# A change to a kernel

A Trainium2 kernel in Tile. Each change is traced through the code before it is run; then its result is given, and at the end why.

## The inputs

From the reference program:

~~~python
kernel_name = 'mk_recurrent_d1_jaxref_r4_19e06c'
def setup_inputs(seed: int=0):
    np.random.seed(seed)
    _w = jnp.asarray
    def _L0_attn_setup():
        import jax, jax.numpy as jnp
        import numpy as np
        EMBED_DIM = 256
        NUM_HEADS = 16
        CONTEXT = 250
        MAX_PERIOD = 10000.0
        HEAD_DIM = EMBED_DIM // NUM_HEADS
        def _apply_rope(q, k):
            B, H, T, D = q.shape
            ds = jnp.arange(D // 2, dtype=jnp.float32)
            freqs = jnp.exp(ds * (-np.log(MAX_PERIOD) * 2.0 / D))
            ts = jnp.arange(T, dtype=jnp.float32)
            ang = ts[:, None] * freqs[None, :]
            cos = jnp.cos(ang)
            sin = jnp.sin(ang)
            def rot(x):
                xr = x.reshape(B, H, T, D // 2, 2)
                xa, xb = (xr[..., 0], xr[..., 1])
                ya = xa * cos - xb * sin
                yb = xa * sin + xb * cos
                return jnp.stack([ya, yb], axis=-1).reshape(B, H, T, D)
            return (rot(q), rot(k))
        key = jax.random.key(seed)
        k1, k2, k3 = jax.random.split(key, 3)
        B, T = (2, 512)
        query = jax.random.normal(k1, (B, T, EMBED_DIM), jnp.float32)
        in_proj_w = jax.random.normal(k2, (3 * EMBED_DIM, EMBED_DIM), jnp.float32) * EMBED_DIM ** (-0.5)
        out_proj_w = jax.random.normal(k3, (EMBED_DIM, EMBED_DIM), jnp.float32) * EMBED_DIM ** (-0.5)
        return {'query': query, 'in_proj_w': in_proj_w, 'out_proj_w': out_proj_w}
    _L0_attn_in = _L0_attn_setup()
    def _L0_ffn_setup():
        import jax, jax.numpy as jnp
        import numpy as np
        import math
        D_IN = 256
        FEATURES = (1024, 1024, 256)
        BATCH, SEQ = (8, 512)
        def _conn_dense(kernel_bool, x):
            w = jnp.where(kernel_bool, jnp.float32(1.0), jnp.float32(-1.0))
            return x @ w
        key = jax.random.key(seed)
        kx, kk0, kk1, kk2 = jax.random.split(key, 4)
        x = jax.random.normal(kx, (BATCH, SEQ, D_IN), dtype=jnp.float32)
        k0 = jax.random.randint(kk0, (2 * D_IN, FEATURES[0]), 0, 2).astype(jnp.bool_)
        k1 = jax.random.randint(kk1, (FEATURES[0], FEATURES[1]), 0, 2).astype(jnp.bool_)
        k2 = jax.random.randint(kk2, (FEATURES[1], FEATURES[2]), 0, 2).astype(jnp.bool_)
        s0 = jnp.asarray(1.0 / math.sqrt(2 * D_IN), dtype=jnp.float32)
        s1 = jnp.asarray(1.0 / math.sqrt(FEATURES[0]), dtype=jnp.float32)
        s2 = jnp.asarray(1.0 / math.sqrt(FEATURES[1]), dtype=jnp.float32)
        return {'x': x, 'k0': k0, 'k1': k1, 'k2': k2, 's0': s0, 's1': s1, 's2': s2}
    _L0_ffn_in = _L0_ffn_setup()
    _d = {'L0_attn_query': _L0_attn_in['query'], 'L0_attn_in_proj_w': _L0_attn_in['in_proj_w'], 'L0_attn_out_proj_w': _L0_attn_in['out_proj_w'], 'L0_ffn_k0': _L0_ffn_in['k0'], 'L0_ffn_k1': _L0_ffn_in['k1'], 'L0_ffn_k2': _L0_ffn_in['k2'], 'L0_ffn_s0': _L0_ffn_in['s0'], 'L0_ffn_s1': _L0_ffn_in['s1'], 'L0_ffn_s2': _L0_ffn_in['s2']}
    _x0 = _d['L0_attn_query']
    _d['L0_attn_query'] = jax.random.normal(jax.random.fold_in(jax.random.key(seed), 1), (8, 512, 256), dtype=_x0.dtype)
    del _x0
    return _d
~~~

## The kernel

This version passes the check below.

~~~python
from contextlib import ExitStack
import concourse.bass as bass
import concourse.tile as tile
from concourse import mybir
from concourse.bass import ds, ts
from concourse.masks import make_identity
from concourse._compat import with_exitstack
F32 = mybir.dt.float32
U8 = mybir.dt.uint8
AF = mybir.ActivationFunctionType
ALU = mybir.AluOpType
HEADS = 16
CONTEXT = 250
MAX_PERIOD = 10000.0
EPS = 1e-5
MASKED = -1e30
@with_exitstack
def tile_attention_times_gated_ffn(
    ctx: ExitStack,
    tc: tile.TileContext,
    x: bass.AP,
    w_qkv: bass.AP,
    w_o: bass.AP,
    k0: bass.AP,
    k1: bass.AP,
    k2: bass.AP,
    s0: bass.AP,
    s1: bass.AP,
    s2: bass.AP,
    rope: bass.AP,
    out: bass.AP,
):
    nc = tc.nc
    P = 128
    B, T, E = x.shape
    H = HEADS
    D = E // H
    NT = T // P
    EC = E // P
    F0, F1 = k0.shape[1], k1.shape[1]
    NF0, NF1 = F0 // P, F1 // P
    WIN = 3 * P
    assert CONTEXT <= 2 * P and D == 16 and EC == 2 and NT == 4
    const = ctx.enter_context(tc.tile_pool(name="const", bufs=1))
    xpool = ctx.enter_context(tc.tile_pool(name="xpool", bufs=3))
    seq = ctx.enter_context(tc.tile_pool(name="seq", bufs=2))
    once = ctx.enter_context(tc.tile_pool(name="once", bufs=1))
    work = ctx.enter_context(tc.tile_pool(name="work", bufs=2))
    small = ctx.enter_context(tc.tile_pool(name="small", bufs=6))
    PSUM = bass.MemoryType.PSUM
    ps_s = ctx.enter_context(tc.tile_pool(name="ps_s", bufs=2, space=PSUM))
    ps_t = ctx.enter_context(tc.tile_pool(name="ps_t", bufs=2, space=PSUM))
    ps_o = ctx.enter_context(tc.tile_pool(name="ps_o", bufs=2, space=PSUM))
    ps_m = ctx.enter_context(tc.tile_pool(name="ps_m", bufs=2, space=PSUM))
    xs = {}
    def load_x(b):
        xs[b] = xpool.tile([P, NT, E], F32, tag="x", name=f"x_{b}")
        nc.sync.dma_start(xs[b], x[b].rearrange("(t p) e -> p t e", p=P))
    load_x(0)
    wqkv_sb = const.tile([P, EC, 3 * E], F32, name="wqkv_sb")
    nc.scalar.dma_start(wqkv_sb, w_qkv.rearrange("(c p) f -> p c f", p=P))
    rope_sb = const.tile([P, 2, NT, D], F32, name="rope_sb")
    for i in range(2):
        nc.sync.dma_start(rope_sb[:, i], rope[i].rearrange("(t p) d -> p t d", p=P))
    s_sb = const.tile([P, 3], F32, name="s_sb")
    for i, s in enumerate((s0, s1, s2)):
        nc.sync.dma_start(s_sb[:, i : i + 1], s.partition_broadcast(P))
    wo_sb = const.tile([P, EC, E], F32, name="wo_sb")
    nc.scalar.dma_start(wo_sb, w_o.rearrange("(c p) f -> p c f", p=P))
    raw = ctx.enter_context(ExitStack())
    raw_pool = raw.enter_context(tc.tile_pool(name="raw", bufs=1))
    kb0 = raw_pool.tile([P, 2 * EC, F0], U8, name="kb0")
    nc.scalar.dma_start(kb0, k0.rearrange("(c p) f -> p c f", p=P))
    kb1 = raw_pool.tile([P, NF0, F1], U8, name="kb1")
    nc.scalar.dma_start(kb1, k1.rearrange("(c p) f -> p c f", p=P))
    kb2 = raw_pool.tile([P, NF1, E], U8, name="kb2")
    nc.scalar.dma_start(kb2, k2.rearrange("(c p) f -> p c f", p=P))
    load_x(1)
    ident = const.tile([P, P], F32, name="ident")
    make_identity(nc, ident)
    mask = const.tile([P, WIN], F32, name="mask")
    nc.gpsimd.memset(mask, 0.0)
    nc.gpsimd.affine_select(
        out=mask, in_=mask, compare_op=ALU.is_ge, fill=MASKED,
        base=2 * P, pattern=[[-1, WIN]], channel_multiplier=1,
    )
    nc.gpsimd.affine_select(
        out=mask, in_=mask, compare_op=ALU.is_ge, fill=MASKED,
        base=CONTEXT - 1 - 2 * P, pattern=[[1, WIN]], channel_multiplier=-1,
    )
    minus_half = const.tile([P, NT], F32, name="minus_half")
    nc.gpsimd.memset(minus_half, -0.5)
    q_pads, v_pads = [], []
    for i in range(2):
        qp = const.tile([P, 2, E], F32, name=f"q_pad{i}")
        nc.vector.memset(qp, 0.0)
        q_pads.append(qp)
        vp = const.tile([P, NT, H, 2 * D], F32, name=f"v_pad{i}")
        nc.gpsimd.memset(vp, 1.0)
        v_pads.append(vp)
    w0_sb = const.tile([P, EC, F0], F32, name="w0_sb")
    w1_sb = const.tile([P, NF0, F1], F32, name="w1_sb")
    w2_sb = const.tile([P, NF1, E], F32, name="w2_sb")
    scales = const.tile([P, 3], F32, name="scales")
    def make_weights():
        nc.vector.tensor_tensor(w0_sb, kb0[:, :EC, :], kb0[:, EC:, :], ALU.subtract)
        for c in range(NF0):
            nc.gpsimd.tensor_scalar(w1_sb[:, c], kb1[:, c], 2.0, -1.0, ALU.mult, ALU.add)
        nc.gpsimd.tensor_scalar(w2_sb, kb2, 2.0, -1.0, ALU.mult, ALU.add)
        for i, by in enumerate((4.0, 2.0, -1.0)):
            nc.vector.tensor_scalar(
                scales[:, i : i + 1], s_sb[:, i : i + 1], by, None, ALU.mult
            )
    def prepare(b):
        st = {
            "xnT": seq.tile([P, EC, T], F32, tag="xnT", name=f"xnT_{b}"),
            "qT": seq.tile([P, 2, EC, T], F32, tag="qT", name=f"qT_{b}"),
            "kT": seq.tile([P, EC, T], F32, tag="kT", name=f"kT_{b}"),
            "v": v_pads[b % 2],
        }
        mv = small.tile([P, NT, 2], F32, tag="mv", name=f"mv_{b}")
        rstd = small.tile([P, NT], F32, tag="rstd", name=f"rstd_{b}")
        def stats():
            for t in range(NT):
                bn = small.tile([P, 6], F32, tag="bn", name=f"bn_{b}_{t}")
                nc.vector.bn_stats(bn, xs[b][:, t, :])
                nc.vector.bn_aggr(mv[:, t, :], bn)
            nc.vector.tensor_scalar(rstd, mv[:, :, 1], EPS, None, ALU.add)
            nc.gpsimd.tensor_tensor(rstd, rstd, minus_half, ALU.pow)
        def norm(t):
            xn = work.tile([P, E], F32, tag="xn", name=f"xn_{b}_{t}")
            nc.vector.tensor_scalar(
                xn, xs[b][:, t, :], mv[:, t, 0:1], rstd[:, t : t + 1],
                ALU.subtract, ALU.mult,
            )
            pt = ps_m.tile([P, EC, P], F32, tag="mm", name=f"xnT_ps_{b}_{t}")
            for c in range(EC):
                nc.tensor.transpose(pt[:, c, :], xn[:, ts(c, P)], ident)
            nc.scalar.copy(st["xnT"][:, :, ts(t, P)], pt)
        def qkv(t):
            qk = ps_m.tile([P, 2 * H, D], F32, tag="mm", name=f"qk_{b}_{t}")
            v = ps_m.tile([P, H, D], F32, tag="mm", name=f"v_{b}_{t}")
            for po, cols in ((qk, slice(0, 2 * E)), (v, slice(2 * E, 3 * E))):
                for c in range(EC):
                    nc.tensor.matmul(
                        po.rearrange("p h d -> p (h d)"),
                        st["xnT"][:, c, ts(t, P)],
                        wqkv_sb[:, c, cols],
                        start=(c == 0),
                        stop=(c == EC - 1),
                    )
            nc.scalar.copy(st["v"][:, t, :, 0:D], v)
            cos = rope_sb[:, 0, t : t + 1, :].to_broadcast([P, 2 * H, D])
            sin = rope_sb[:, 1, t : t + 1, :].to_broadcast([P, 2 * H, D])
            by_cos = work.tile([P, 2 * H, D], F32, tag="by_cos", name=f"by_cos_{b}_{t}")
            by_sin = work.tile([P, 2 * H, D], F32, tag="by_sin", name=f"by_sin_{b}_{t}")
            nc.vector.tensor_tensor(by_cos, qk, cos, ALU.mult)
            for i in range(2):
                nc.vector.tensor_tensor(
                    by_sin[:, :, i::2], qk[:, :, 1 - i :: 2], sin[:, :, i::2], ALU.mult
                )
            qp = q_pads[t % 2]
            for par in range(2):
                a, s = (
                    z[:, :H].rearrange("p (j two) d -> p j two d", two=2)[:, :, par]
                    for z in (by_cos, by_sin)
                )
                o = qp[:, par].rearrange("p (j two d) -> p j two d", two=2, d=D)
                nc.gpsimd.tensor_tensor(o[:, :, par], a, s, ALU.add)
            k = work.tile([P, H, D], F32, tag="k", name=f"k_{b}_{t}")
            nc.gpsimd.tensor_tensor(k, by_cos[:, H:], by_sin[:, H:], ALU.add)
            st["rot", t] = qp, k.rearrange("p h d -> p (h d)")
        def turn(t):
            qp, k = st.pop(("rot", t))
            pq = ps_m.tile([P, 2, EC, P], F32, tag="mm", name=f"qT_ps_{b}_{t}")
            for par in range(2):
                for c in range(EC):
                    nc.tensor.transpose(pq[:, par, c, :], qp[:, par, ts(c, P)], ident)
            for par in range(2):
                nc.scalar.copy(st["qT"][:, par, :, ts(t, P)], pq[:, par])
            pk = ps_m.tile([P, EC, P], F32, tag="mm", name=f"kT_ps_{b}_{t}")
            for c in range(EC):
                nc.tensor.transpose(pk[:, c, :], k[:, ts(c, P)], ident)
            nc.vector.tensor_copy(st["kT"][:, :, ts(t, P)], pk)
        units = [stats, lambda: norm(0)]
        for t in range(NT):
            if t + 1 < NT:
                units.append(lambda t=t: (norm(t + 1), qkv(t)))
            else:
                units.append(lambda t=t: qkv(t))
            units.append(lambda t=t: turn(t))
        return st, units
    def ffn(b, st):
        h1 = hpool.tile([P, NF0, T], F32, tag="h1", name=f"h1_{b}")
        h2 = hpool.tile([P, NF1, T], F32, tag="h2", name=f"h2_{b}")
        def layer(dst, src, w, nc_in, scale, f):
            ph = ps_m.tile([P, T], F32, tag="mm", name=f"h_ps_{b}_{f}")
            for c in range(nc_in):
                nc.tensor.matmul(
                    ph, w[:, c, ts(f, P)], src[:, c, :],
                    start=(c == 0), stop=(c == nc_in - 1),
                )
            nc.scalar.activation(dst[:, f, :], ph, AF.Relu, scale=scale)
        def last(t):
            if t == 0:
                st["gate"] = once.tile([P, NT, E], F32, tag="gate", name=f"gate_{b}")
            gate = st["gate"]
            pz = ps_m.tile([P, E], F32, tag="mm", name=f"z_ps_{b}_{t}")
            for c in range(NF1):
                nc.tensor.matmul(
                    pz, h2[:, c, ts(t, P)], w2_sb[:, c, :],
                    start=(c == 0), stop=(c == NF1 - 1),
                )
            den = work.tile([P, E], F32, tag="den", name=f"den_{b}_{t}")
            nc.scalar.activation(den, pz, AF.Exp, scale=scales[:, 2:3])
            z = work.tile([P, E], F32, tag="z", name=f"z_{b}_{t}")
            nc.vector.tensor_scalar(z, pz, s_sb[:, 2:3], None, ALU.mult)
            nc.gpsimd.tensor_scalar(den, den, 1.0, None, ALU.add)
            nc.vector.reciprocal(den, den)
            nc.gpsimd.tensor_tensor(gate[:, t, :], z, den, ALU.mult)
        units = []
        for f in range(NF0):
            units.append(
                lambda f=f: layer(h1, st["xnT"], w0_sb, EC, scales[:, 0:1], f)
            )
        for f in range(NF1):
            units.append(lambda f=f: layer(h2, h1, w1_sb, NF0, scales[:, 1:2], f))
        for t in range(NT):
            units.append(lambda t=t: last(t))
        return units
    pairs = [
        (8 * c + 2 * r + par, 8 * c + 2 * (r + 1) + par)
        for c in range(EC)
        for par in range(2)
        for r in (0, 2)
    ]
    def scores(b, st, t, h):
        j0 = max(0, t - 2)
        n = (t + 1 - j0) * P
        par, c, r = h % 2, h // 8, 32 * (h % 8 // 2)
        sc = ps_s.tile([P, WIN], F32, tag="sc", name=f"sc_{b}_{t}_{h}")
        nc.tensor.matmul(
            sc[:, :n],
            st["qT"][r : r + 32, par, c, ts(t, P)],
            st["kT"][r : r + 32, c, ds(j0 * P, n)],
            start=True,
            stop=True,
        )
        neg = probs.tile([P, WIN], F32, tag="neg", name=f"neg_{b}_{t}_{h}")
        low = small.tile([P, 1], F32, tag="low", name=f"low_{b}_{t}_{h}")
        nc.vector.tensor_tensor_reduce(
            out=neg[:, :n], in0=sc[:, :n], in1=mask[:, WIN - n :],
            scale=-(D ** -0.5), scalar=3e38, op0=ALU.add, op1=ALU.min, accum_out=low,
        )
        p = probs.tile([P, WIN], F32, tag="p", name=f"p_{b}_{t}_{h}")
        nc.scalar.activation(p[:, :n], neg[:, :n], AF.Exp, bias=low, scale=-1.0)
        return p
    def values(b, st, t, h, p, po):
        j0 = max(0, t - 2)
        nk = t + 1 - j0
        pt = ps_t.tile([P, 3, P], F32, tag="pt", name=f"pt_{b}_{t}_{h}")
        for j in range(nk):
            nc.tensor.transpose(pt[:, j, :], p[:, ts(j, P)], ident)
        pT = probs.tile([P, 3, P], F32, tag="pT", name=f"pT_{b}_{t}_{h}")
        if h % 4 < 2:
            nc.vector.tensor_copy(pT[:, :nk], pt[:, :nk])
        else:
            nc.scalar.copy(pT[:, :nk], pt[:, :nk])
        i = h % 4
        def weighted():
            for j in range(nk):
                nc.tensor.matmul(
                    po[32 * i : 32 * i + 32, h // 4, :],
                    st["v"][:, j0 + j, h, :],
                    pT[:, j, :],
                    start=(j == 0),
                    stop=(j == nk - 1),
                )
        return weighted
    def finish(b, st, t, po):
        oT = work.tile([P, 4, P], F32, tag="oT", name=f"oT_{b}_{t}")
        nc.scalar.copy(oT, po)
        def normalise():
            pn = ps_m.tile([P, H, 2 * D], F32, tag="mm", name=f"o_ps_{b}_{t}")
            for k in range(4):
                nc.tensor.transpose(
                    pn[:, 4 * k : 4 * k + 4, :].rearrange("p h d -> p (h d)"),
                    oT[:, k, :],
                    ident,
                )
            rs = small.tile([P, H, 1], F32, tag="rs", name=f"rs_{b}_{t}")
            nc.vector.reciprocal(rs, pn[:, :, D : D + 1])
            o = work.tile([P, H, D], F32, tag="o", name=f"o_{b}_{t}")
            nc.vector.tensor_tensor(
                o, pn[:, :, 0:D], rs.to_broadcast([P, H, D]), ALU.mult
            )
            st["o", t] = o.rearrange("p h d -> p (h d)")
        def turn():
            o = st.pop(("o", t))
            pn = ps_m.tile([P, EC, P], F32, tag="mm", name=f"on_ps_{b}_{t}")
            for c in range(EC):
                nc.tensor.transpose(pn[:, c, :], o[:, ts(c, P)], ident)
            onT = work.tile([P, EC, P], F32, tag="onT", name=f"onT_{b}_{t}")
            nc.vector.tensor_copy(onT, pn)
            st["onT", t] = onT
        def project():
            onT = st.pop(("onT", t))
            if t == 0:
                st["att"] = once.tile([P, NT, E], F32, tag="att", name=f"att_{b}")
            pp = ps_m.tile([P, E], F32, tag="mm", name=f"att_ps_{b}_{t}")
            for c in range(EC):
                nc.tensor.matmul(
                    pp, onT[:, c, :], wo_sb[:, c, :],
                    start=(c == 0), stop=(c == EC - 1),
                )
            nc.scalar.copy(st["att"][:, t, :], pp)
        return [normalise, turn, project]
    def combine(b, st, t):
        att = st["att"][:, t, :]
        nc.vector.tensor_tensor(att, att, st["gate"][:, t, :], ALU.mult)
        nc.gpsimd.tensor_tensor(att, att, xs[b][:, t, :], ALU.add)
        nc.sync.dma_start(out[b, ts(t, P), :], att)
    st, units = prepare(0)
    for u in units[:2]:
        u()
    make_weights()
    raw.close()
    probs = ctx.enter_context(tc.tile_pool(name="probs", bufs=3))
    hpool = ctx.enter_context(tc.tile_pool(name="hpool", bufs=1))
    for u in units[2:]:
        u()
    late = []
    for b in range(B):
        if b + 2 < B:
            load_x(b + 2)
        fillers = ffn(b, st)
        nxt = None
        if b + 1 < B:
            nxt, ahead = prepare(b + 1)
            gap = len(fillers) / len(ahead)
            for i, u in enumerate(ahead):
                fillers.insert(int(i * gap) + i, u)
        steps = [(t, pr) for t in range(NT) for pr in pairs]
        every = len(fillers) / len(steps)
        done = 0
        pending = None
        po = None
        for n, (t, pr) in enumerate(steps + [(None, None)]):
            if t is not None:
                if pr is pairs[0]:
                    po_now = ps_o.tile([P, 4, P], F32, tag="po", name=f"po_{b}_{t}")
                cur = (t, pr, [scores(b, st, t, h) for h in pr], po_now)
            else:
                cur = None
            if pending is not None:
                pt_, ppr, ps, ppo = pending
                weighted = [
                    values(b, st, pt_, h, p, ppo) for h, p in zip(ppr, ps, strict=True)
                ]
            if late:
                late.pop(0)()
            while done < len(fillers) and done < (n + 1) * every:
                fillers[done]()
                done += 1
            if pending is not None:
                for w in weighted:
                    w()
                if ppr is pairs[-1]:
                    late += finish(b, st, pt_, ppo)
            pending = cur
        late += [
            lambda b=b, st=st: [combine(b, st, t) for t in range(NT)]
        ]
        st = nxt
    for u in late:
        u()
def _rope(t, d):
    import numpy as np
    i = np.arange(d // 2, dtype=np.float32)
    freqs = np.exp(i * np.float32(-np.log(MAX_PERIOD) * 2.0 / d)).astype(np.float32)
    ang = np.arange(t, dtype=np.float32)[:, None] * freqs[None, :]
    cos, sin = np.cos(ang), np.sin(ang)
    both = np.stack([cos, cos], -1), np.stack([-sin, sin], -1)
    return np.stack([z.reshape(t, d) for z in both]).astype(np.float32)
def kernel(**inputs):
    import numpy as np
    import concourse.bacc as bacc
    from concourse.bass_utils import run_bass_kernel_spmd
    given = {k: np.asarray(v) for k, v in inputs.items()}
    x = given["L0_attn_query"]
    B, T, E = x.shape
    laid_out = {
        "x": x,
        "w_qkv": given["L0_attn_in_proj_w"].T,
        "w_o": given["L0_attn_out_proj_w"].T,
        "k0": given["L0_ffn_k0"],
        "k1": given["L0_ffn_k1"],
        "k2": given["L0_ffn_k2"],
        "s0": given["L0_ffn_s0"].reshape(1),
        "s1": given["L0_ffn_s1"].reshape(1),
        "s2": given["L0_ffn_s2"].reshape(1),
        "rope": _rope(T, E // HEADS),
    }
    nc = bacc.Bacc("TRN2", target_bir_lowering=False, num_devices=1)
    arrays, args = {}, []
    for name, a in laid_out.items():
        a = np.ascontiguousarray(a)
        arrays[f"in_{name}_dram"] = a
        args.append(
            nc.dram_tensor(
                f"in_{name}_dram", a.shape, mybir.dt.from_np(a.dtype), kind="ExternalInput"
            ).ap()
        )
    args.append(nc.dram_tensor("out_dram", (B, T, E), F32, kind="ExternalOutput").ap())
    with tile.TileContext(nc) as tc:
        tile_attention_times_gated_ffn(tc, *args)
    r = run_bass_kernel_spmd(nc, [arrays], core_ids=[0])
    return r.results[0]["out_dram"]
~~~

## The check

Each version is built for the chip and then run in the instruction-level simulator with its race detector on. The run must end, and the outputs must be finite and agree with the reference within bounds. A version can fail by a data race, a semaphore race, a deadlock, NaN or inf, wrong values, a read of memory that it has not written, or a refusal by the build. The simulator fills memory that was never written with NaN and refuses most reads of bytes that still belong to an earlier tile. Tile gives a tile its slot at its first write; tiles of one tag take their slots in the order in which the code first writes them, while other ready work may be reordered; a deadlock over slots is found when the kernel is built.

## Change 1, to the kernel above

~~~diff
--- before.py
+++ after.py
@@ -6,6 +6,7 @@
 from concourse.masks import make_identity
 from concourse._compat import with_exitstack
 F32 = mybir.dt.float32
+F32R = mybir.dt.float32r
 U8 = mybir.dt.uint8
 AF = mybir.ActivationFunctionType
 ALU = mybir.AluOpType
@@ -98,22 +99,38 @@
         vp = const.tile([P, NT, H, 2 * D], F32, name=f"v_pad{i}")
         nc.gpsimd.memset(vp, 1.0)
         v_pads.append(vp)
-    w0_sb = const.tile([P, EC, F0], F32, name="w0_sb")
-    w1_sb = const.tile([P, NF0, F1], F32, name="w1_sb")
-    w2_sb = const.tile([P, NF1, E], F32, name="w2_sb")
-    scales = const.tile([P, 3], F32, name="scales")
+    w0_sb = const.tile([P, EC, F0], F32R, name="w0_sb")
+    w1_sb = const.tile([P, NF0, F1], F32R, name="w1_sb")
+    w2_sb = const.tile([P, NF1, E], F32R, name="w2_sb")
+    sgn = const.tile([P, 3], F32, name="sgn")
+    sgn2 = const.tile([P, 3], F32, name="sgn2")
+    sgnn = const.tile([P, 3], F32, name="sgnn")
+    scales = const.tile([P, 2], F32, name="scales")
     def make_weights():
-        nc.vector.tensor_tensor(w0_sb, kb0[:, :EC, :], kb0[:, EC:, :], ALU.subtract)
+        nc.vector.tensor_scalar(sgn2, s_sb, 0.0, None, ALU.is_gt)
+        nc.vector.tensor_scalar(sgnn, s_sb, 0.0, None, ALU.is_lt)
+        nc.vector.tensor_tensor(sgn, sgn2, sgnn, ALU.subtract)
+        nc.vector.tensor_scalar(sgn2, sgn, 2.0, None, ALU.mult)
+        nc.vector.tensor_scalar(sgnn, sgn, -1.0, None, ALU.mult)
+        w0_raw = raw_pool.tile([P, EC, F0], F32, name="w0_raw")
+        nc.vector.tensor_tensor(w0_raw, kb0[:, :EC, :], kb0[:, EC:, :], ALU.subtract)
+        nc.vector.tensor_scalar(w0_sb, w0_raw, sgn[:, 0:1], None, ALU.mult)
         for c in range(NF0):
-            nc.gpsimd.tensor_scalar(w1_sb[:, c], kb1[:, c], 2.0, -1.0, ALU.mult, ALU.add)
+            nc.gpsimd.tensor_scalar(
+                w1_sb[:, c], kb1[:, c], sgn2[:, 1:2], sgnn[:, 1:2], ALU.mult, ALU.add
+            )
         nc.gpsimd.tensor_scalar(w2_sb, kb2, 2.0, -1.0, ALU.mult, ALU.add)
-        for i, by in enumerate((4.0, 2.0, -1.0)):
-            nc.vector.tensor_scalar(
-                scales[:, i : i + 1], s_sb[:, i : i + 1], by, None, ALU.mult
-            )
+        mag = small.tile([P, 3], F32, name="mag")
+        nc.vector.tensor_tensor(mag, s_sb, sgn, ALU.mult)
+        nc.vector.tensor_scalar(
+            mag[:, 0:1], mag[:, 0:1], 8.0, mag[:, 1:2], ALU.mult, ALU.mult
+        )
+        nc.vector.tensor_tensor(scales[:, 0:1], mag[:, 0:1], s_sb[:, 2:3], ALU.mult)
+        nc.vector.tensor_scalar(scales[:, 1:2], scales[:, 0:1], -1.0, None, ALU.mult)
     def prepare(b):
         st = {
-            "xnT": seq.tile([P, EC, T], F32, tag="xnT", name=f"xnT_{b}"),
+            "xh": once.tile([P, EC, T], F32R, tag="xh", name=f"xh_{b}"),
+            "xl": once.tile([P, EC, T], F32R, tag="xl", name=f"xl_{b}"),
             "qT": seq.tile([P, 2, EC, T], F32, tag="qT", name=f"qT_{b}"),
             "kT": seq.tile([P, EC, T], F32, tag="kT", name=f"kT_{b}"),
             "v": v_pads[b % 2],
@@ -136,15 +153,23 @@
             pt = ps_m.tile([P, EC, P], F32, tag="mm", name=f"xnT_ps_{b}_{t}")
             for c in range(EC):
                 nc.tensor.transpose(pt[:, c, :], xn[:, ts(c, P)], ident)
-            nc.scalar.copy(st["xnT"][:, :, ts(t, P)], pt)
+            hi = st["xh"][:, :, ts(t, P)]
+            nc.scalar.copy(hi, pt)
+            xnT = work.tile([P, EC, P], F32, tag="xnT", name=f"xnT_{b}_{t}")
+            nc.vector.tensor_copy(xnT, pt)
+            st["xnT", t] = xnT
+            nc.vector.tensor_tensor(
+                st["xl"][:, :, ts(t, P)], pt, hi.bitcast(F32), ALU.subtract
+            )
         def qkv(t):
             qk = ps_m.tile([P, 2 * H, D], F32, tag="mm", name=f"qk_{b}_{t}")
             v = ps_m.tile([P, H, D], F32, tag="mm", name=f"v_{b}_{t}")
+            xnT = st.pop(("xnT", t))
             for po, cols in ((qk, slice(0, 2 * E)), (v, slice(2 * E, 3 * E))):
                 for c in range(EC):
                     nc.tensor.matmul(
                         po.rearrange("p h d -> p (h d)"),
-                        st["xnT"][:, c, ts(t, P)],
+                        xnT[:, c, :],
                         wqkv_sb[:, c, cols],
                         start=(c == 0),
                         stop=(c == EC - 1),
@@ -190,43 +215,64 @@
                 units.append(lambda t=t: qkv(t))
             units.append(lambda t=t: turn(t))
         return st, units
+    TH = T // 2
     def ffn(b, st):
-        h1 = hpool.tile([P, NF0, T], F32, tag="h1", name=f"h1_{b}")
-        h2 = hpool.tile([P, NF1, T], F32, tag="h2", name=f"h2_{b}")
-        def layer(dst, src, w, nc_in, scale, f):
-            ph = ps_m.tile([P, T], F32, tag="mm", name=f"h_ps_{b}_{f}")
+        hs = {}
+        def layer(name, src, w, nc_in, half, f):
+            if f == 0:
+                hs[name] = [
+                    hpool.tile(
+                        [P, NF0, TH], F32R, tag=f"{name}{p}", name=f"{name}{p}_{b}_{half}"
+                    )
+                    for p in "hl"
+                ]
+            ph = ps_m.tile([P, TH], F32, tag="mm", name=f"h_ps_{b}_{f}")
             for c in range(nc_in):
-                nc.tensor.matmul(
-                    ph, w[:, c, ts(f, P)], src[:, c, :],
-                    start=(c == 0), stop=(c == nc_in - 1),
-                )
-            nc.scalar.activation(dst[:, f, :], ph, AF.Relu, scale=scale)
+                for i in range(2):
+                    nc.tensor.matmul(
+                        ph, w[:, c, ts(f, P)], src(i, c),
+                        start=(c == 0 and i == 0), stop=(c == nc_in - 1 and i == 1),
+                    )
+            hi, lo = (d[:, f, :] for d in hs[name])
+            nc.scalar.activation(hi, ph, AF.Relu)
+            nc.vector.scalar_tensor_tensor(
+                lo, ph, 0.0, hi.bitcast(F32), ALU.max, ALU.subtract
+            )
         def last(t):
             if t == 0:
                 st["gate"] = once.tile([P, NT, E], F32, tag="gate", name=f"gate_{b}")
             gate = st["gate"]
             pz = ps_m.tile([P, E], F32, tag="mm", name=f"z_ps_{b}_{t}")
             for c in range(NF1):
-                nc.tensor.matmul(
-                    pz, h2[:, c, ts(t, P)], w2_sb[:, c, :],
-                    start=(c == 0), stop=(c == NF1 - 1),
-                )
+                for i, part in enumerate(hs["h2"]):
+                    nc.tensor.matmul(
+                        pz, part[:, c, ts(t % 2, P)], w2_sb[:, c, :],
+                        start=(c == 0 and i == 0), stop=(c == NF1 - 1 and i == 1),
+                    )
             den = work.tile([P, E], F32, tag="den", name=f"den_{b}_{t}")
-            nc.scalar.activation(den, pz, AF.Exp, scale=scales[:, 2:3])
+            nc.scalar.activation(den, pz, AF.Exp, scale=scales[:, 1:2])
             z = work.tile([P, E], F32, tag="z", name=f"z_{b}_{t}")
-            nc.vector.tensor_scalar(z, pz, s_sb[:, 2:3], None, ALU.mult)
+            nc.vector.tensor_scalar(z, pz, scales[:, 0:1], None, ALU.mult)
             nc.gpsimd.tensor_scalar(den, den, 1.0, None, ALU.add)
             nc.vector.reciprocal(den, den)
             nc.gpsimd.tensor_tensor(gate[:, t, :], z, den, ALU.mult)
         units = []
-        for f in range(NF0):
-            units.append(
-                lambda f=f: layer(h1, st["xnT"], w0_sb, EC, scales[:, 0:1], f)
-            )
-        for f in range(NF1):
-            units.append(lambda f=f: layer(h2, h1, w1_sb, NF0, scales[:, 1:2], f))
-        for t in range(NT):
-            units.append(lambda t=t: last(t))
+        for half in range(2):
+            xs_ = st["xh"], st["xl"]
+            for f in range(NF0):
+                units.append(
+                    lambda f=f, half=half: layer(
+                        "h1", lambda i, c: xs_[i][:, c, ts(half, TH)], w0_sb, EC, half, f
+                    )
+                )
+            for f in range(NF1):
+                units.append(
+                    lambda f=f, half=half: layer(
+                        "h2", lambda i, c: hs["h1"][i][:, c, :], w1_sb, NF0, half, f
+                    )
+                )
+            for t in range(2 * half, 2 * half + 2):
+                units.append(lambda t=t: last(t))
         return units
     pairs = [
         (8 * c + 2 * r + par, 8 * c + 2 * (r + 1) + par)
~~~

### Trace

1. The diff, in order.
   - `F32R` is added.
   - `w0_sb`, `w1_sb`, `w2_sb` become F32R; `sgn`, `sgn2`, `sgnn` are new const tiles; `scales` shrinks to two columns.
   - `make_weights` folds the signs of s0 and s1 into w0 and w1, with `w0_raw` in `raw_pool` and `mag` in `small`.
   - `xnT` leaves `seq` (bufs=2). `xh` and `xl`, F32R [P,2,512], go to `once` (bufs=1), tags "xh" and "xl".
   - `norm` writes `xh`, a per-tile `xnT` in `work` (bufs=2) and `xl`; `qkv` reads the per-tile `xnT`.
   - `ffn` works on halves of 256 columns, with tags h1h, h1l, h2h, h2l in `hpool`. Each layer sums high and low parts into one "mm" PSUM tile.
   - The unit list becomes 2 × (8 + 8 + 2) = 36.

2. Weights. `sgn2` and `sgnn` are first comparison results, `sgn` is their difference, and both are then rewritten as 2·sgn and −sgn before w1 reads them. w1 = 2·sgn·k − sgn = sgn·(2k − 1). Relu commutes with a positive scale, so the factors 4·|s0| and 2·|s1| may move to the end. `scales[:, 0:1]` = 8·|s0|·|s1|·s2 and column 1 is its negative. The old results are kept, including for zero or negative scales. Every column is written before `last` reads it.

3. Operand legality. `tensor_scalar` takes one or two [P,1] fp32 scalars from SBUF, and the mixed 8.0 and `mag[:, 1:2]` is one immediate and one pointer. The GpSimd operations touch SBUF only. `scalar_tensor_tensor(lo, ph, 0.0, hi.bitcast(F32), ...)` has one PSUM tensor input and one SBUF input, within the limit of one from PSUM that the Trainium skill's PSUM page gives. The xl subtraction has the same form. Each new FFN matmul has F32R on both sides. The skill does not list what a builder requires of float32r operands, but the printed producers write F32R outputs.

4. SBUF, in bytes per partition after `raw.close()`.
   - const: 6144 + 512 + 2048 + 512 + 1536 + 4096 + 16384 + 8192 + 32768 + 8192 = 80384, plus about 192 of tiny tiles.
   - xpool 12288; seq 2 × (8192 + 4096) = 24576; once 4 × 4096 = 16384.
   - work 2 × 13312 = 26624; small about 1344; probs 3 × 4608 = 13824; hpool 4 × 8192 = 32768.
   - Sum: about 208384. The SBUF page's usable ≈208 KiB is 212992, so it fits with about 4.5 KiB left. The raw phase holds 14336 + 8192 = 22528 in place of the 46592 of probs and hpool, so it is smaller.

5. FFN halves. For half 0, `ts(0, 256)` serves `last(0)` and `last(1)` with `t % 2` = 0, 1; for half 1, columns 256 to 511 serve t = 2, 3. `half` is bound as a default of the outer lambda, so the inner `src` sees the right one. h1 of half 1 takes the single h1h slot after half 0's h2 layers, all earlier in the code, have read it. h2 of half 1 waits for `last(0)` and `last(1)`, also earlier. These closures and slots are sound.

6. `xnT` in `work`: `norm(1)` runs before `qkv(0)`, so two tiles live at once, and `norm(2)` is written after `qkv(0)`. Two slots suffice. For b = 0, `prepare(0)` completes before `ffn(0)`, and `xh_0` meets a free slot.

7. Does `xh_1` get a slot in time? `ffn(0)` is interleaved with `prepare(1)`: `ahead` has 2 + 8 = 10 units, `gap` = 36 / 10 = 3.6, and unit i is inserted at `int(i * gap) + i`.
   - i=0, `stats`: position 0.
   - i=1, `norm(0)`: 3 + 1 = 4, after three FFN units.
   - i=2, `norm(1), qkv(0)`: 7 + 2 = 9, after seven FFN units.
   - i=5: 18 + 5 = 23, so half 1's first h1 unit (FFN index 18) comes after it.
   Half 1's h1 units, FFN indices 18 to 25, read `xh_0` and `xl_0` at columns 256 to 511. `norm(0)` and `norm(1)` of batch 1 are therefore written well before the last reads of `xh_0`.

8. Could that be only a delay? `nc.scalar.copy(hi, pt)` is the first write of `xh_1`; tag "xh" has one slot, so it waits for all accessors of `xh_0`, up to h1 half 1, f = 7. Other ready ScalarE work may pass it. The PSUM slots decide. `xnT_ps_1_0` is a "mm" tile of `ps_m`, bufs=2. Its transposes need only `xs`, `mv` and `rstd`, so it takes one slot. It cannot be released, because the copy into `hi` and the subtraction into `xl` still have to read it.

9. With one "mm" slot left, FFN units 3 to 6 pass through one at a time. Then `xnT_ps_1_1`, from `norm(1)` at position 9, must be written before any later "mm" tile. Its readers include `nc.scalar.copy(hi, pt)` into the same unplaced `xh_1`, so it holds the second slot.
   The next in tag order is `qk_1_0`, which finds no slot. The `h_ps_0` tiles of half 1 stand behind it, and their matmuls are exactly what would release `xh_0`. The circle is: xh_1 waits for xh_0; xh_0 waits for half 1's h1 matmuls; those wait for a "mm" slot; both slots wait for xh_1.

10. Can reordering open it? Tiles of one tag are first written in code order, so no half 1 `ph` can overtake `xnT_ps_1_0` or `xnT_ps_1_1`. The extra `work` copy of xnT frees `qkv` from xh but does not free `pt`. `xl` has the same single slot and the same readers. In the earlier code `xnT` had two slots in `seq`, so batch 1's copy could land while batch 0's was being read.

11. Weighing: the arithmetic, operand forms and space raise no fault. The slot circle arises at the first overlap of batch 0's FFN with batch 1's preparation, on every schedule the tag order allows. The forecast is a deadlock over the "xh" slot and the two "mm" slots, to be found when the kernel is built.

Verdict before the run: it deadlocks (chance of passing: 4 in 100).

### Result

The version deadlocked.

~~~text
DeadlockException: Deadlock detected!
Tile x_3_2014 (needed by I-2015, InstDMACopy from kernel.py::59) is waiting for a slot of tag 'x' of pool 'xpool' (bufs=3); all of that tag's slots are held by x_0_85, x_1_107, x_2_332.
Tile xh_1_334 (needed by I-443, InstTensorCopy from kernel.py::157) is waiting for a slot of tag 'xh' of pool 'once' (bufs=1); all of that tag's slots are held by xh_0_139.
Tile xn_2_0_2138 (needed by I-2139, InstTensorScalarPtr from kernel.py::149) is waiting for a slot of tag 'xn' of pool 'work' (bufs=2); all of that tag's slots are held by xn_1_2_910, xn_1_3_1247.
Tile oT_0_2_1561 (needed by I-1562, InstTensorCopy from kernel.py::328) is waiting for a slot of tag 'oT' of pool 'work' (bufs=2); all of that tag's slots are held by oT_0_0_694, oT_0_1_1159.
If the tiles on a line above must be live at the same time, raise bufs= for their tag or give some of them another tag.
  line 461, in kernel: with tile.TileContext(nc) as tc:
~~~

## Trying a fix

Steps 7 to 9 found it: `xh_1_334`, first written by I-443, waits for the one `xh` slot of `xh_0_139`. A repair must put batch 1's `norm` units after FFN index 25; a second slot pair needs 8192 bytes, and step 4 leaves about 4.5 KiB.

~~~diff
--- before.py
+++ after.py
@@ -384,7 +384,8 @@
         if b + 1 < B:
             nxt, ahead = prepare(b + 1)
-            gap = len(fillers) / len(ahead)
+            free_at = 2 * NF0 + NF1 + 2
+            gap = (len(fillers) - free_at) / len(ahead)
             for i, u in enumerate(ahead):
-                fillers.insert(int(i * gap) + i, u)
+                fillers.insert(free_at + int(i * gap) + i, u)
         steps = [(t, pr) for t in range(NT) for pr in pairs]
         every = len(fillers) / len(steps)
~~~

`free_at` is 26 and `gap` is 1.0, so `stats` goes to position 26 and the last `turn` to 44 of 46. Every reader of `xh_0` and `xl_0` then precedes the first "mm" tile of batch 1's preparation, and the later batches repeat this. No space is added. The risk is a fault in float32r rules that the deadlock hid; the slot order itself looks closed. Chance of passing: 87 in 100.

The patched version passed the check.

The run confirms that preparing batch 1 after the last `xh_0` readers cures the deadlock; the patched version was not run on a chip. It gives up weaving that preparation among the first 26 FFN units, and moves `stats` later than the slot needs. The cause's "must" is too strong: freeing space for a second slot pair, or three half-width slots per tag at 4096 bytes more, are other places to mend.

## Why change 1 failed

The deciding rule comes from the statement of the check: tiles of one tag are first written in code order. The copies out of `xnT_ps_1_0` and `xnT_ps_1_1` wait for the "xh" slot, so these two tiles keep both "mm" slots and hold back every later "mm" tile, among them the `h_ps_0` tiles whose matmuls would free the "xh" slot. Before the change, `xnT` had two slots in `seq`, so the next batch's copy never waited for this batch's readers.

On a chip. The build stops while the instructions are being ordered, so no program exists and nothing reaches a chip.

The trace in hindsight. Steps 7 to 9 decided it: the insert positions 4, 9 and 23, the single "xh" slot and the two "mm" slots recount correctly, and so does the space total of 208384 in step 4. One sentence of step 10 is false: the extra `work` copy does not free `qkv` from `xh`, because Tile makes the VectorE read of `pt` wait for the ScalarE read of the same bank that is written before it. So `qk_1_0` lacks its operand as well as a slot, and the tag order keeps the later "mm" tiles behind it in either case. The forecast does not rest on that sentence. The message does not list the "mm" holders, so that part of step 9 is inferred, though the held `xn` and `oT` tiles agree with it. The legality of float32r operands in step 3 was left open; the patched version keeps them and passes the build and the simulator.

To carry over. When a tile moves to a pool with fewer slots in code that weaves the next batch's producers among this batch's readers, check whether the last reader comes after the next first write. If it does, check whether the reader needs a slot of another tag that the waiting producers hold, or a tile that its tag's order puts behind one that depends on a waiting producer.
